# Per-schedule tables for the expert, normalise and routing pieces, with a tighter schedule for rounds without edge steps

A Trainium2 kernel in raw Bass, reviewed for correctness before it was run.

## The reference

~~~python
import numpy as np
import jax
import jax.numpy as jnp
def _softmax(x, axis=-1):
    return jax.nn.softmax(x, axis=axis)
def _gelu(x):
    return jax.nn.gelu(x, approximate=True)
def _silu(x):
    return jax.nn.silu(x)
def _sigmoid(x):
    return jax.nn.sigmoid(x)
def _layernorm(x, axis=-1, eps=1e-05):
    m = jnp.mean(x, axis=axis, keepdims=True)
    v = jnp.var(x, axis=axis, keepdims=True)
    return (x - m) / jnp.sqrt(v + eps)
def _scatter_add(tgt, idx, src, axis=0):
    return tgt.at[idx].add(src)
def _segment_sum(src, seg, n):
    return jax.ops.segment_sum(src, seg, n)
kernel_name = 'mk_gps_d1_gnn_r8_88e38e'
def setup_inputs(seed: int=0):
    np.random.seed(seed)
    _w = jnp.asarray
    def _rec_inputs():
        import jax
        import jax.numpy as jnp
        _gk = jax.random.key(seed)
        x = -0.0003713 + 1 * jax.random.normal(jax.random.fold_in(_gk, 1), (6250, 256), jnp.float32)
        src = jax.random.randint(jax.random.fold_in(_gk, 2), (200000,), 0, 6250, jnp.int32)
        dst = jnp.minimum((6250 * jax.random.uniform(jax.random.fold_in(_gk, 3), (200000,)) ** 2.0).astype(jnp.int32), 49999)
        _o = jnp.argsort(dst, stable=True)
        src = src[_o]
        dst = dst[_o]
        return (x, src, dst)
    x, src, dst = _rec_inputs()
    def _L0_gnn_setup():
        import jax, jax.numpy as jnp
        import numpy as np
        N_NODES = 6250
        N_EDGES = 100000
        D = 256
        key = jax.random.key(seed)
        k_x, k_e, k_w1, k_w2 = jax.random.split(key, 4)
        x = jax.random.normal(k_x, (N_NODES, D), dtype=jnp.float32)
        edge_index = jax.random.randint(k_e, (2, N_EDGES), 0, N_NODES, dtype=jnp.int64)
        W1 = jax.random.normal(k_w1, (D, D // 2), dtype=jnp.float32) * (1.0 / np.sqrt(D))
        b1 = jnp.zeros((D // 2,), dtype=jnp.float32)
        W2 = jax.random.normal(k_w2, (D // 2, 1), dtype=jnp.float32) * (1.0 / np.sqrt(D // 2))
        b2 = jnp.zeros((1,), dtype=jnp.float32)
        return {'x': x, 'edge_index': edge_index, 'W1': W1, 'b1': b1, 'W2': W2, 'b2': b2}
    _L0_gnn_all = _L0_gnn_setup()
    _L0_gnn_in = {k: v for k, v in _L0_gnn_all.items() if k in ('W1', 'b1', 'W2', 'b2')}
    del _L0_gnn_all
    def _L0_mix_setup():
        import jax, jax.numpy as jnp
        import numpy as np
        HEADS = 8
        EPS = 1e-05
        def _ln(t, w, b, headc):
            m = jnp.mean(t, axis=-1, keepdims=True)
            d = t - m
            std = jnp.sqrt(jnp.sum(d * d, axis=-1, keepdims=True) / (headc - 1))
            return w * (d / (std + EPS)) + b
        key = jax.random.key(seed)
        B, N, C = (32, 512, 256)
        headc = C // HEADS
        x = jax.random.normal(key, (B, N, C), dtype=jnp.float32)
        return {'x': x, 'kln_weight': jnp.ones((HEADS, 1, headc), dtype=jnp.float32), 'kln_bias': jnp.zeros((HEADS, 1, headc), dtype=jnp.float32), 'vln_weight': jnp.ones((HEADS, 1, headc), dtype=jnp.float32), 'vln_bias': jnp.zeros((HEADS, 1, headc), dtype=jnp.float32)}
    _L0_mix_all = _L0_mix_setup()
    _L0_mix_in = {k: v for k, v in _L0_mix_all.items() if k in ('kln_weight', 'kln_bias', 'vln_weight', 'vln_bias')}
    del _L0_mix_all
    def _L0_ffn_setup():
        import jax, jax.numpy as jnp
        import numpy as np
        E, D, H, TOP_K = (6, 256, 256, 2)
        ROUTER_H = D // 2
        key = jax.random.key(seed)
        ks = jax.random.split(key, 12)
        s = 1.0 / np.sqrt(D)
        sh = 1.0 / np.sqrt(H)
        sr = 1.0 / np.sqrt(ROUTER_H)
        return {'features': jax.random.normal(ks[0], (8, 512, D), dtype=jnp.float32), 'router_w1': jax.random.uniform(ks[1], (D, ROUTER_H), jnp.float32, -s, s), 'router_b1': jnp.zeros((ROUTER_H,), jnp.float32), 'router_w2': jax.random.uniform(ks[2], (ROUTER_H, E), jnp.float32, -sr, sr), 'router_b2': jnp.zeros((E,), jnp.float32), 'expert_w1': jax.random.uniform(ks[3], (E, D, H), jnp.float32, -s, s), 'expert_b1': jnp.zeros((E, H), jnp.float32), 'expert_w2': jax.random.uniform(ks[4], (E, H, H), jnp.float32, -sh, sh), 'expert_b2': jnp.zeros((E, H), jnp.float32), 'expert_w3': jax.random.uniform(ks[5], (E, H, D), jnp.float32, -sh, sh), 'expert_b3': jnp.zeros((E, D), jnp.float32)}
    _L0_ffn_all = _L0_ffn_setup()
    _L0_ffn_in = {k: v for k, v in _L0_ffn_all.items() if k in ('router_w1', 'router_b1', 'router_w2', 'router_b2', 'expert_w1', 'expert_b1', 'expert_w2', 'expert_b2', 'expert_w3', 'expert_b3')}
    del _L0_ffn_all
    return {'x': x, 'src': src, 'dst': dst, 'L0_gnn_W1': _L0_gnn_in['W1'], 'L0_gnn_b1': _L0_gnn_in['b1'], 'L0_gnn_W2': _L0_gnn_in['W2'], 'L0_gnn_b2': _L0_gnn_in['b2'], 'L0_mix_kln_weight': _L0_mix_in['kln_weight'], 'L0_mix_kln_bias': _L0_mix_in['kln_bias'], 'L0_mix_vln_weight': _L0_mix_in['vln_weight'], 'L0_mix_vln_bias': _L0_mix_in['vln_bias'], 'L0_ffn_router_w1': _L0_ffn_in['router_w1'], 'L0_ffn_router_b1': _L0_ffn_in['router_b1'], 'L0_ffn_router_w2': _L0_ffn_in['router_w2'], 'L0_ffn_router_b2': _L0_ffn_in['router_b2'], 'L0_ffn_expert_w1': _L0_ffn_in['expert_w1'], 'L0_ffn_expert_b1': _L0_ffn_in['expert_b1'], 'L0_ffn_expert_w2': _L0_ffn_in['expert_w2'], 'L0_ffn_expert_b2': _L0_ffn_in['expert_b2'], 'L0_ffn_expert_w3': _L0_ffn_in['expert_w3'], 'L0_ffn_expert_b3': _L0_ffn_in['expert_b3']}
def reference(x, src, dst, L0_gnn_W1, L0_gnn_b1, L0_gnn_W2, L0_gnn_b2, L0_mix_kln_weight, L0_mix_kln_bias, L0_mix_vln_weight, L0_mix_vln_bias, L0_ffn_router_w1, L0_ffn_router_b1, L0_ffn_router_w2, L0_ffn_router_b2, L0_ffn_expert_w1, L0_ffn_expert_b1, L0_ffn_expert_w2, L0_ffn_expert_b2, L0_ffn_expert_w3, L0_ffn_expert_b3):
    import jax
    import jax.numpy as jnp
    def _L0_gnn_ref(x, edge_index, W1, b1, W2, b2):
        import jax, jax.numpy as jnp
        import numpy as np
        N_NODES = 6250
        N_EDGES = 100000
        D = 256
        row, col = (edge_index[0], edge_index[1])
        neigh = x[col]
        h = jax.nn.relu(neigh @ W1 + b1)
        w = jax.nn.sigmoid(h @ W2 + b2)
        num = jax.ops.segment_sum(neigh * w, row, num_segments=N_NODES)
        den = jax.ops.segment_sum(w, row, num_segments=N_NODES)
        out = jnp.where(den > 0, num / jnp.maximum(den, 1e-12), 0.0)
        return out
    def _L0_mix_ref(x, kln_weight, kln_bias, vln_weight, vln_bias):
        import jax, jax.numpy as jnp
        import numpy as np
        HEADS = 8
        EPS = 1e-05
        def _ln(t, w, b, headc):
            m = jnp.mean(t, axis=-1, keepdims=True)
            d = t - m
            std = jnp.sqrt(jnp.sum(d * d, axis=-1, keepdims=True) / (headc - 1))
            return w * (d / (std + EPS)) + b
        B, N, C = x.shape
        headc = C // HEADS
        qkv = x.reshape(B, N, HEADS, headc).transpose(0, 2, 1, 3)
        k = _ln(qkv, kln_weight, kln_bias, headc)
        v = _ln(qkv, vln_weight, vln_bias, headc)
        kv = jnp.einsum('bhnd,bhne->bhde', k, v) / N
        out = jnp.einsum('bhnd,bhde->bhne', qkv, kv)
        out = out.transpose(0, 2, 1, 3).reshape(B, N, C)
        return out + x
    def _L0_ffn_ref(features, router_w1, router_b1, router_w2, router_b2, expert_w1, expert_b1, expert_w2, expert_b2, expert_w3, expert_b3):
        import jax, jax.numpy as jnp
        import numpy as np
        E, D, H, TOP_K = (6, 256, 256, 2)
        ROUTER_H = D // 2
        rh = jax.nn.relu(features @ router_w1 + router_b1)
        expert_logits = jax.nn.softmax(rh @ router_w2 + router_b2, axis=-1)
        top_w, top_i = jax.lax.top_k(expert_logits, TOP_K)
        routing_weights = jax.nn.softmax(top_w, axis=-1)
        h1 = jax.nn.relu(jnp.einsum('bsd,edh->bseh', features, expert_w1) + expert_b1)
        h2 = jax.nn.relu(jnp.einsum('bseh,ehf->bsef', h1, expert_w2) + expert_b2)
        expert_out = jnp.einsum('bsef,efo->bseo', h2, expert_w3) + expert_b3
        sel = jnp.take_along_axis(expert_out, top_i[:, :, :, None], axis=2)
        combined = jnp.sum(sel * routing_weights[..., None], axis=2)
        return combined
    edge_index = jnp.stack([src, dst])
    xn = _layernorm(x, axis=-1)
    x = x + _L0_gnn_ref(xn, edge_index, L0_gnn_W1, L0_gnn_b1, L0_gnn_W2, L0_gnn_b2) + _L0_mix_ref(xn[None], L0_mix_kln_weight, L0_mix_kln_bias, L0_mix_vln_weight, L0_mix_vln_bias)[0]
    x = x + _L0_ffn_ref(_layernorm(x, axis=-1)[None], L0_ffn_router_w1, L0_ffn_router_b1, L0_ffn_router_w2, L0_ffn_router_b2, L0_ffn_expert_w1, L0_ffn_expert_b1, L0_ffn_expert_w2, L0_ffn_expert_b2, L0_ffn_expert_w3, L0_ffn_expert_b3)[0]
    return x
_drawn_inputs = setup_inputs
def setup_inputs(seed=0):
    import zlib
    import numpy as np
    out = dict(_drawn_inputs(seed))
    spreads = {'L0_gnn_b1': (0.0, 2.0),
     'L0_mix_kln_weight': (1.0, 0.2),
     'L0_mix_kln_bias': (0.0, 0.459),
     'L0_mix_vln_weight': (1.0, 0.2),
     'L0_mix_vln_bias': (0.0, 0.457),
     'L0_ffn_router_b1': (0.0, 0.626),
     'L0_ffn_router_b2': (0.0, 0.412),
     'L0_ffn_expert_b1': (0.0, 0.8),
     'L0_ffn_expert_b2': (0.0, 0.8),
     'L0_ffn_expert_b3': (0.0, 0.33)}
    factors = {'L0_gnn_W1': 3.075,
     'L0_gnn_W2': 3.003,
     'L0_ffn_expert_w1': 3.374,
     'L0_ffn_expert_w2': 2.885}
    for name, (base, spread) in spreads.items():
        noise = np.random.default_rng([zlib.crc32(name.encode()), seed]).standard_normal(out[name].shape)
        drawn = base * np.exp(spread * noise) if base else spread * noise
        out[name] = jnp.asarray(drawn.astype(out[name].dtype))
    for name, factor in factors.items():
        out[name] = (out[name] * factor).astype(out[name].dtype)
    return out
~~~

## The kernel before

This version passed the check below.

Parts that the change does not touch are left out, as marked.

~~~python
from contextlib import ExitStack
import numpy as np
import concourse.bass as bass
from concourse import mybir
ALU = mybir.AluOpType
ACT = mybir.ActivationFunctionType
AX = mybir.AxisListType
F32 = mybir.dt.float32
I32 = mybir.dt.int32
U32 = mybir.dt.uint32
P = 128
NODES, DIM = 6250, 256
EDGES = 200000
HID = 128
HEADS = 8
HEAD_DIM = DIM // HEADS
EXPERTS = 6
HALVES = DIM // P
LN_EPS = 1e-5
HEAD_EPS = 1e-5
BLOCKS = -(-NODES // P)
LAST_ROWS = NODES - (BLOCKS - 1) * P
ROW = DIM + 1
LEVELS = 18
COLS = -(-EDGES // P**2) * P
HALF = 2**LEVELS // P // 2
TAIL = COLS - HALF
TURNED = 7
LAG = 2
STATS_AFTER = ((2, 0), (3, 0))
FRONT_FIRST = (1, 6)
FRONT_AT = {(8, 6): (6, 7), (9, 6): (7, 9), (10, 6): (9, 10), (11, 10): (10, 11), (11, 6): (11, 13), (12, 11): (13, 14),
            (12, 6): (14, 15), (13, 12): (15, 16), (13, 6): (16, 18), (14, 13): (18, 19), (14, 6): (19, 20), (15, 14): (20, 22)}
FRONT_END = ((15, 6), (16, 15), (16, 6))
GATED_AT = {(17, 16): (0, 24), (17, 6): (24, 49)}
MIX_AT = {(18, 17): (0, 5), (18, 6): (5, 8)}
MIX_AFTER = {2: 8, 8: 9, 14: 10, 20: 11, 26: 12}
MIX_FIRST = 8
MIX_TILES = 4
MIX_BATCHES = -(-BLOCKS // MIX_TILES)
Y_SLOTS = 4
LOAD_ROWS = 125
LOAD_COLS = EDGES // LOAD_ROWS
DST_BITS = 13
DST_MASK = 2**DST_BITS - 1
BLOCK_SHIFT = DST_BITS + 7
KEY_BASE = 0x38000000
PAD_KEY = float(np.array([KEY_BASE | (BLOCKS * P) << DST_BITS], np.int32).view(np.float32)[0])
CHUNKS = -(-EDGES // P)
TILES = COLS // P
GROUP = 16
GROUPS_PER_BLOCK = 2
STEPS_PER_BLOCK = GROUP * GROUPS_PER_BLOCK
STEPS = STEPS_PER_BLOCK * BLOCKS
assert STEPS >= CHUNKS
SHARED = 2
SHARED_AT = BLOCKS + 1
CUT_ROUNDS = -(-(CHUNKS + BLOCKS - 1) // STEPS_PER_BLOCK)
CUT_STEPS = CUT_ROUNDS * STEPS_PER_BLOCK
assert COLS >= CUT_STEPS + STEPS_PER_BLOCK and COLS >= STEPS + STEPS_PER_BLOCK
PLACES = 8
SUM_BANKS = 4
assert STEPS_PER_BLOCK % SUM_BANKS == 0
BANK = 512
PICKS = 3
RUNS = ((0, 4), (4, 8), (8, 12), (12, GROUP))
def expert_places(first, second, third, gates, bias, begin):
    return dict(first=first, second=second, third=third, add=[at + 1 for at in third], gates=gates, bias=bias, begin=begin)
BESIDE = expert_places([5 * e for e in range(EXPERTS)], [5 * e + 2 for e in range(EXPERTS)], [5 * e + 4 for e in range(EXPERTS)], 1, 2, 3)
ALONE = expert_places([0, 3, 8, 13, 18, 23], [5, 10, 15, 20, 25, 28], [11, 16, 21, 26, 29, 30], 0, 2, 3)
NORM_AT, ROOT_AT = 6, 12
NORM_PIECES = 10
TURN_AT, ROUTER_AT, LOGITS_AT = 18, 20, 22
PEAK_AT, PROBS_AT, TOP_AT, INDEX_AT, SHARE_AT, MOVE_AT, SPREAD_AT = 24, 26, 27, 28, 29, 30, 31
for places in (BESIDE, ALONE):
    assert places["first"][-1] < MOVE_AT and places["begin"] < places["add"][0] and places["add"][-1] <= SPREAD_AT < STEPS_PER_BLOCK
def splits(level):
    return level not in (TURNED, LEVELS - 1, LEVELS)
def exchanges_before(level, bit):
    return level * (level - 1) // 2 + level - 1 - bit
def has_lone(bit, half):
    return distance(bit) >= P and bit >= TURNED and half == (bit < LEVELS - 1)
def stored_pairs(bit, half):
    if half == 0:
        return 0, HALF
    return HALF, COLS if bit < TURNED or distance(bit) < P else HALF + TAIL // (2 * P) * 2 * P
def instructions(level, bit, half):
    if bit == LEVELS - 1:
# ... lines 89 to 102 left out
def gps_layer(nc, a, out, y_table, kept_keys):
    with ExitStack() as ctx:
        def sb(name, shape, dt=F32):
            return ctx.enter_context(nc.sbuf_tensor(name, shape, dt))
        def sem(name):
            return ctx.enter_context(nc.semaphore(name))
# ... lines 109 to 120 left out
        N_FIELDS = 6
# ... lines 122 to 211 left out
        turned = ctx.enter_context(nc.psum_tensor("turned", [P, 4 * BANK], F32))
        front = ctx.enter_context(nc.psum_tensor("front", [P, 4 * BANK], F32))
# ... lines 214 to 249 left out
        S = {name: sem(name) for name in names}
# ... lines 251 to 256 left out
        N_CONSTS = 16
        SPREAD_LINKS = 3
        N_SMALL = 13
        N_MIX_LOADS = 6
        FULL = BLOCKS - 1
        PAIRS = FULL // 2
        TABLE_PARTS = ((0, P), (P, HALF), (HALF, COLS))
        X_PARTS = ((0, 21), (21, BLOCKS))
        N_NORM, N_ROUTE = 8, 10
        FFN_LINKS = N_NORM + N_ROUTE
# ... lines 267 to 284 left out
        def _(sp):
# ... lines 286 to 301 left out
            with nc.allow_non_contiguous_dma(reason="biases and head weights with the feature on the partition, once"):
                for bias, name in ((b1, "L0_ffn_expert_b1"), (b2, "L0_ffn_expert_b2")):
                    for h in range(HALVES):
                        sp.dma_start(bias[:, :, h], a[name][:, h * P:(h + 1) * P].rearrange("e p -> p e")).then_inc(S["small_loaded"], 16)
                for t, name in ((k_col_w, "kln_weight"), (k_col_b, "kln_bias")):
                    for h in range(HALVES):
# ... lines 308 to 341 left out
        def _(pool):
# ... lines 343 to 379 left out
            pool.wait_ge(S["pool_step"], n + 1)
            nc.gpsimd.tensor_tensor(centre[:, :], centre[:, :], ident[:, :], ALU.add).then_inc(S["consts"], 1)
            pool.nop().then_inc(S["zed_ready"], 1)
            for part, (at, to) in enumerate(X_PARTS):
                mean, variance, scale, shift = x_mean_var[:, at:to, 0], x_mean_var[:, at:to, 1], x_rstd[:, at:to], x_bias[:, at:to]
                links = n + 3 * part
                pool.wait_ge(S["x_stats_ready"], to)
                nc.gpsimd.tensor_scalar(shift, variance, LN_EPS, None, ALU.add).then_inc(S["pool_step"], 1)
                pool.wait_ge(S["pool_step"], links + 2)
                nc.gpsimd.tensor_tensor(scale, shift, minus_half[:, at:to], ALU.pow).then_inc(S["pool_step"], 1)
# ... lines 390 to 393 left out
            n += 7
            def spread(u, tiles, first):
                links = first + SPREAD_LINKS * u
                heads = tiles * HEADS
# ... lines 398 to 403 left out
                pool.wait_ge(S["pool_step"], links + 1)
                nc.gpsimd.tensor_tensor(std_eps[:, 0:heads], std[:, 0:heads], head_eps[:, 0:heads], ALU.add).then_inc(S["pool_step"], 1)
                pool.wait_ge(S["pool_step"], links + 2)
                nc.gpsimd.tensor_tensor(over_std[:, 0:heads], std_eps[:, 0:heads], minus_one[:, 0:heads], ALU.pow).then_inc(S["pool_step"], 1)
# ... lines 408 to 427 left out
            pool.wait_ge(S["pool_step"], n + 4)
            nc.gpsimd.tensor_tensor(kv_b, kv_b, z_row, ALU.add).then_inc(S["pool_step"], 1)
            pool.wait_ge(S["pool_step"], n + 5)
            for h in range(HALVES):
# ... lines 432 to 434 left out
            pool.wait_ge(S["pool_step"], n + 5 + 3 * HALVES)
            nc.gpsimd.tensor_tensor(kv_a, kv_a, kv_b, ALU.add).then_inc(S["pool_step"], 1)
            pool.wait_ge(S["pool_step"], n + 6 + 3 * HALVES)
            nc.gpsimd.tensor_tensor(kv_a, kv_a, z_row, ALU.add).then_inc(S["pool_step"], 1)
            pool.wait_ge(S["pool_step"], n + 7 + 3 * HALVES)
            nc.gpsimd.tensor_tensor(kv_a, kv_a, same_head[:, :].unsqueeze(1).broadcast_to([P, HALVES, P]),
# ... lines 441 to 444 left out
            nc.gpsimd.tensor_tensor(kv[:, :, :], kv_a, ident[:, :].unsqueeze(1).broadcast_to([P, HALVES, P]),
                                    ALU.add).then_inc(S["kv_final"], 1)
            pool.wait_ge(S["kv_final"], 1)
            for s in range(Y_SLOTS):
                pool.wait_ge(y_stored[s], 16 * (FULL // Y_SLOTS + (s == 0)))
            nc.gpsimd.memset(acc_mem[:, :], 0.0).then_inc(S["acc_zeroed"], 1)
            def gather_round(i, staged_before):
                for g in range(GROUPS_PER_BLOCK):
                    pool.wait_ge(S["idx_staged"], GROUPS_PER_BLOCK * i + g + 1 + staged_before)
                    for start, end in RUNS:
                        pool.wait_ge(S["sum_ps"], STEPS_PER_BLOCK * i + g * GROUP + end + STEPS_PER_BLOCK - GROUP)
                        pool.nop().then_inc(S["slot_free"], 1)
                        for slot in range(start, end):
# ... lines 458 to 476 left out
        def _(act):
# ... lines 478 to 481 left out
            act.wait_ge(S["x_norm"], 1)
            def norm(u, tiles):
                act.wait_ge(S["xT_ps"], u)
                for s in range(tiles):
# ... lines 486 to 497 left out
            def front_round(u):
# ... lines 499 to 502 left out
                act.wait_ge(S["hid_ps"], u + 1)
                nc.scalar.activation(hid[:, 0:tiles * P], ps_hid[:, 0:tiles * P], ACT.Relu, bias=gnn_b1[:, 0:1]).then_inc(S["hid_ready"], 1)
                following = not isinstance(u, int) or u + 1 <= PAIRS
                if following:
# ... lines 507 to 525 left out
            def finish_front():
                act.wait_ge(S["z_summed"], 1 + PAIRS + 1)
                nc.scalar.activation(kv_a, ps_z[:, :, 0:P], ACT.Copy).then_inc(S["z_copied"], 1)
                nc.scalar.activation(z_sum, ps_z[:, :, P], ACT.Copy).then_inc(S["z_copied"], 1)
                nc.scalar.activation(gate, ps_logit, ACT.Sigmoid, bias=gnn_b2[:, 0:1]).then_inc(S["gate_ready"], 1)
                act.wait_ge(S["z_row_ps"], HALVES)
                nc.scalar.activation(z_row, ps_z_row, ACT.Copy).then_inc(S["z_row_ready"], 1)
# ... lines 533 to 570 left out
            def stage(i, t, g):
                at = slice(g * GROUP, (g + 1) * GROUP)
                act.wait_ge(S["sum_ps"], STEPS_PER_BLOCK * i + GROUP * (g + 1))
                nc.scalar.activation(step_idx[:, at], step_dst[:, bass.ds(STEPS_PER_BLOCK * t + GROUP * g, GROUP)],
                                     ACT.Copy).then_inc(S["idx_staged"], 1)
            def relu(m, slot, ps_done, ps, sb_t, bias, ready):
                act.wait_ge(ps_done, m + 1)
                for h in range(HALVES):
                    nc.scalar.activation(sb_t[:, slot % 2, h, :], ps[:, h, :], ACT.Relu, bias=bias[:, slot, h:h + 1]).then_inc(ready, 1)
            def act_round(i, t, n, steps, experts, lead, mixing=False):
                places = BESIDE if steps else ALONE
                for j in range(STEPS_PER_BLOCK):
# ... lines 583 to 585 left out
                        stage(i, t, 1)
                    if steps and j == GROUP + 2:
                        stage(i + 1, t + 1, 0)
                    if experts and j == places["gates"]:
                        act.wait_ge(S["gatesT_ps"], n + 1)
                        nc.scalar.activation(gates_T, ps_gates_T, ACT.Copy).then_inc(S["gatesT_ready"], 1)
                    if experts and j in places["first"]:
                        e = places["first"].index(j)
                        relu(EXPERTS * n + e, e, S["h1_ps"], ps_h1, h1_T, b1, S["h1_ready"])
                    if experts and j in places["second"]:
                        e = places["second"].index(j)
                        relu(EXPERTS * n + e, e, S["h2_ps"], ps_h2, h2_T, b2, S["h2_ready"])
                    if lead and j == ROOT_AT:
                        act.wait_ge(S["x2_var"], n + 2)
                        nc.scalar.activation(rstd[:, 1:2], mean_var[:, 1:2], ACT.Sqrt, bias=ln_eps[:, 0:1]).then_inc(S["x2_std"], 1)
                    if lead and j == TURN_AT:
                        act.wait_ge(S["x2T_ps"], n + 2)
                        nc.scalar.activation(next_T, ps_x2T, ACT.Copy).then_inc(S["x2T_ready"], 1)
                    if lead and j == ROUTER_AT:
                        act.wait_ge(S["router_ps"], n + 2)
                        nc.scalar.activation(router_hid, ps_router, ACT.Relu, bias=router_b1[:, 0:1]).then_inc(S["router_ready"], 1)
                    if lead and j == PEAK_AT:
                        act.wait_ge(S["logit_max_ready"], n + 2)
                        nc.scalar.activation(exp_l[:, :], ps_l, ACT.Exp, bias=logit_max[:, 0:1],
                                             accum_out=exp_sum[:, 0:1]).then_inc(S["exp_ready"], 1)
                    if lead and j == MOVE_AT:
                        act.wait_ge(S["x2T_ready"], n + 2)
                        nc.scalar.activation(this_T, next_T, ACT.Copy).then_inc(S["this_ready"], 1)
                    if lead and j == TOP_AT:
                        act.wait_ge(S["top_diff_ready"], n + 2)
                        nc.scalar.activation(top_w[:, 1:2], top_w[:, 0:1], ACT.Exp).then_inc(S["top_exp_ready"], 1)
            keep_rel(0)
            stage(0, 0, 0)
            act.wait_ge(S["places_ps"], 1)
            act.wait_ge(S["chunk_step"], 16)
            nc.scalar.activation(step_acc, front[0:1, 0:COLS], ACT.Copy).then_inc(S["places_ready"], 1)
            keep_rel(1)
            keep_rel(2)
            act_round(0, 0, -2, True, False, False, mixing=True)
            act_round(1, 1, -1, True, False, True)
            with nc.scalar.Fori(2, BLOCKS) as i:
# ... lines 627 to 648 left out
        def _(pe):
            pe.nop().then_inc(S["z_summed"], 1)
            pe.nop().then_inc(S["sum_ps"], STEPS_PER_BLOCK)
            pe.wait_ge(S["consts"], N_CONSTS)
            pe.wait_ge(S["small_loaded"], 16 * N_SMALL)
# ... lines 654 to 708 left out
            def mix(batch):
# ... lines 710 to 719 left out
                last.then_inc(S["mix_ps"], 1)
            def turn(level, bit):
                held = keys[exchanges_before(level, bit) % 2]
                for half in range(2):
# ... lines 724 to 752 left out
            def step(i, j, marked_before):
                slot, group = j % GROUP, j // GROUP
                for start, end in RUNS:
                    if slot == start:
                        pe.wait_ge(S["onehot_ready"], STEPS_PER_BLOCK * i + group * GROUP + end + marked_before)
                pe.wait_ge(S["sum_added"], STEPS_PER_BLOCK * i + j + 1)
                pe.wait_ge(rows_in[slot], 16 * (GROUPS_PER_BLOCK * i + group + 1))
                nc.tensor.matmul(ps_sum[j % SUM_BANKS], onehot[:, j, :], gathered[:, slot, :], start=True,
# ... lines 761 to 785 left out
            def pe_round(i, n, steps, experts, lead, mixing=False, marked_before=0):
                places = BESIDE if steps else ALONE
                for j in range(STEPS_PER_BLOCK):
# ... lines 789 to 792 left out
                    if experts and j == places["gates"]:
                        pe.wait_ge(S["gates_ready"], n + 1)
                        nc.tensor.transpose(ps_gates_T, gates[:, :], ident[:, :]).then_inc(S["gatesT_ps"], 1)
                    if experts and j == places["bias"]:
                        pe.wait_ge(S["gatesT_ready"], n + 1)
                        nc.tensor.matmul(ps_b3, gates_T, b3[:, :], start=True, stop=True).then_inc(S["b3_ps"], 1)
                    if experts and j in places["first"]:
                        first_layer(n, places["first"].index(j))
                    if experts and j in places["second"]:
                        second_layer(EXPERTS * n + places["second"].index(j), places["second"].index(j))
                    if experts and j in places["third"]:
                        third_layer(EXPERTS * n + places["third"].index(j), places["third"].index(j))
                    if lead and j == TURN_AT:
                        pe.wait_ge(S["x2_norm"], n + 2)
                        pe.wait_ge(S["y_begun"], n + 1)
                        for h in range(HALVES):
                            last = nc.tensor.transpose(ps_x2T[:, h, :], xn2[:, h * P:(h + 1) * P], ident[:, :])
                        last.then_inc(S["x2T_ps"], 1)
                    if lead and j == ROUTER_AT:
                        pe.wait_ge(S["x2T_ready"], n + 2)
                        for h in range(HALVES):
                            last = nc.tensor.matmul(ps_router, router_w1[:, h, :], next_T[:, h, :], start=(h == 0), stop=(h == 1))
                        last.then_inc(S["router_ps"], 1)
                    if lead and j == LOGITS_AT:
                        pe.wait_ge(S["router_ready"], n + 2)
                        nc.tensor.matmul(ps_l, router_hid, router_w2[:, :], start=True, stop=False)
                        nc.tensor.matmul(ps_l, ones[0:1, :], router_b2[:, :], start=False, stop=True).then_inc(S["logits_ps"], 1)
            pe.wait_ge(S["places_ready"], 1)
            pe.wait_ge(S["flag_step"], 7)
            pe_round(0, -2, True, False, False, mixing=True)
            pe.wait_ge(S["mix_done"], MIX_BATCHES)
            pe_round(1, -1, True, False, True)
            pe.wait_ge(S["weights_loaded"], 16 * 3 * EXPERTS)
            with nc.tensor.Fori(2, BLOCKS) as i:
                pe_round(i, i - 2, True, True, True)
            pe_round(None, BLOCKS - 2, False, True, True)
            pe_round(None, BLOCKS - 1, False, True, False)
            pe.wait_ge(S["flag_ready"], 1)
            with nc.tensor.If(pe.value_load(late_flag[:, :], min_val=0, max_val=1)):
                pe.wait_ge(S["sum_added"], SUM_BANKS + STEPS)
                pe.wait_ge(S["ey_added"], 1 + EXPERTS * BLOCKS)
                pe.wait_ge(S["below_ready"], 4)
                for n, (which, at) in enumerate(((0, 0), (0, 1), (1, 1))):
# ... lines 836 to 869 left out
        def _(dve):
# ... lines 871 to 879 left out
            dve.wait_ge(S["key_step"], 3)
            nc.vector.tensor_scalar(sign[:, 0:1], row_odd[:, :], -2.0, 1.0, ALU.mult, ALU.add).then_inc(S["key_step"], 1)
            nc.vector.tensor_scalar(sign[:, 1:2], row_odd[:, :], 2.0, -1.0, ALU.mult, ALU.add).then_inc(S["key_step"], 1)
            dve.wait_ge(S["edges_loaded"], 32)
            nc.vector.tensor_scalar(src_in[0:LOAD_ROWS, :], src_in[0:LOAD_ROWS, :], DST_BITS, KEY_BASE, ALU.logical_shift_left,
# ... lines 885 to 903 left out
            def exchange(level, bit, half):
# ... lines 905 to 923 left out
                else:
                    runs = lower.shape[1]
                    for r in range(min(runs, len(negated))):
# ... lines 927 to 929 left out
                        for t in range(2):
                            nc.vector.scalar_tensor_tensor(outs[t][:, pick_runs, :], pair[1 - n], -1.0, pair[n], ALU.mult,
                                                           ops[t]).then_inc(sorted_half[t if both else half], 1)
                if has_lone(bit, half):
                    if first and level >= LEVELS - 1:
# ... lines 935 to 948 left out
            def fields(part):
                at, to = TABLE_PARTS[part]
                dve.wait_ge(S["sorted_turned"], 1 if to <= HALF else 2)
                bits = turned[:, at:to].bitcast(I32)
                nc.vector.tensor_scalar(step_dst[:, at:to].bitcast(I32), bits, DST_MASK, None, ALU.bitwise_and).then_inc(S["fields_ready"], 1)
# ... lines 954 to 972 left out
            nc.vector.tensor_tensor(straddles, last_block_of, first_block, ALU.is_gt).then_inc(S["chunk_step"], 1)
            nc.vector.scalar_tensor_tensor(to_shared, shared_no, float(SHARED_AT), first_block, ALU.add, ALU.subtract).then_inc(S["chunk_step"], 1)
            nc.vector.tensor_tensor(span, last_node, first_node, ALU.subtract).then_inc(S["chunk_step"], 1)
            dve.wait_ge(S["chunk_step"], 9)
            nc.vector.tensor_tensor(shift, to_shared, straddles, ALU.mult).then_inc(S["chunk_step"], 1)
            nc.vector.tensor_tensor(low, first_lane, straddles, ALU.mult).then_inc(S["chunk_step"], 1)
            dve.wait_ge(S["chunk_step"], 11)
            nc.vector.tensor_tensor(to_shared, shift, first_block, ALU.add).then_inc(S["chunk_step"], 1)
            dve.wait_ge(S["chunk_step"], 12)
            nc.vector.tensor_scalar(place, to_shared, float(ROW), None, ALU.mult).then_inc(S["place_ready"], 1)
# ... lines 983 to 987 left out
            dve.wait_ge(S["chunk_step"], 13)
            nc.vector.tensor_tensor(share_low, share_low, low.unsqueeze(2).broadcast_to([P, TILES, BLOCKS]),
                                    ALU.mult).then_inc(S["chunk_step"], 1)
            dve.wait_ge(S["chunk_step"], 15)
            nc.vector.tensor_reduce(row_sums[:, BLOCKS:2 * BLOCKS + 1], begun.rearrange("p c b -> p b c"), AX.X, ALU.add).then_inc(S["marks_ready"], 1)
            dve.wait_ge(S["chunk_step"], 16)
            nc.vector.tensor_reduce(row_sums[:, 0:BLOCKS], share_low.rearrange("p c b -> p b c"), AX.X, ALU.add).then_inc(S["marks_ready"], 1)
            fields(1)
            fields(2)
            def check_chunks():
                dve.wait_ge(S["marks_ps"], 1)
                nc.vector.tensor_scalar(is_earlier[:, :], ps_share_low, edge_no[:, 0:1], None, ALU.is_le).then_inc(S["flag_step"], 1)
                for n, after_step in enumerate((STEPS_PER_BLOCK + NORM_AT + 2, NORM_AT + 3)):
                    nc.vector.tensor_scalar(unfit[:, n * BLOCKS:(n + 1) * BLOCKS], lane[0:1, 0:BLOCKS], float(STEPS_PER_BLOCK),
                                            float(after_step), ALU.mult, ALU.add).then_inc(S["flag_step"], 1)
                dve.wait_ge(S["flag_step"], 3)
                nc.vector.tensor_scalar(is_later[:, 1:BLOCKS + 1], is_earlier[:, :], -1.0, 1.0, ALU.mult, ALU.add).then_inc(S["flag_step"], 1)
                for n, beyond in enumerate((ALU.is_gt, ALU.is_lt)):
                    limit = unfit[:, n * BLOCKS:(n + 1) * BLOCKS]
                    nc.vector.tensor_tensor(limit, ps_begun[0:1, 0:BLOCKS], limit, beyond).then_inc(S["flag_step"], 1)
                nc.vector.tensor_copy(unfit[:, 2 * BLOCKS:2 * BLOCKS + 1], ps_begun[0:1, BLOCKS:BLOCKS + 1]).then_inc(S["flag_step"], 1)
                dve.wait_ge(S["flag_step"], 7)
                nc.vector.tensor_reduce(unfit[:, 2 * BLOCKS + 1:2 * BLOCKS + 2], unfit[:, 0:2 * BLOCKS + 1], AX.X, ALU.max).then_inc(S["flag_step"], 1)
                dve.wait_ge(S["flag_step"], 8)
                nc.vector.tensor_scalar(late_flag[:, :], unfit[:, 2 * BLOCKS + 1:2 * BLOCKS + 2], 1.0, None, ALU.min).then_inc(S["flag_ready"], 1)
                dve.wait_ge(S["flag_ready"], 1)
            def mark(first, step, at, count):
                dve.wait_ge(S["sum_ps"], first + count)
                nc.vector.tensor_tensor(onehot[:, at:at + count, :], lane[:, :].unsqueeze(1).broadcast_to([P, count, P]),
                                        step_rel[:, bass.ds(step, count)].unsqueeze(2).broadcast_to([P, count, P]),
# ... lines 1018 to 1021 left out
            def add_sums(i, j):
# ... lines 1023 to 1025 left out
                dve.wait_ge(S["sum_added"], at + SUM_BANKS)
                dve.wait_ge(S["sum_ps"], at + 1 + STEPS_PER_BLOCK)
                nc.vector.tensor_tensor(sums, sums, ps_sum[j % SUM_BANKS], ALU.add).then_inc(S["sum_added"], 1)
            def shared_sums(b):
                return acc_mem[:, bass.ds(SHARED_AT * ROW + ROW * (b & (SHARED - 1)), ROW)]
            def normalise(n, b, steps, piece):
                links = FFN_LINKS * n + piece + 1
                own = acc_mem[:, bass.ds(ROW * b, ROW)]
                if piece == 0:
                    dve.wait_ge(S["sum_added"], SUM_BANKS + steps)
                    nc.vector.scalar_tensor_tensor(own, shared_sums(b + 1), is_later[:, bass.ds(b, 1)], own, ALU.mult, ALU.add).then_inc(S["ffn_step"], 1)
                    dve.wait_ge(S["ffn_step"], links)
                    dve.nop().then_inc(S["ffn_pass"], 1)
                if piece == 1:
                    dve.wait_ge(S["sum_added"], SUM_BANKS + steps)
                    dve.nop().then_inc(S["ffn_pass"], 1)
                    nc.vector.tensor_copy(shared_sums(b + 1), is_later[:, 0:1].broadcast_to([P, ROW])).then_inc(S["ffn_step"], 1)
                    nc.vector.scalar_tensor_tensor(own, shared_sums(b), is_earlier[:, bass.ds(b, 1)], own, ALU.mult, ALU.add).then_inc(S["ffn_step"], 1)
                    dve.wait_ge(S["ffn_step"], links + 1)
                    dve.nop().then_inc(S["ffn_pass"], 1)
                if piece == 2:
                    dve.wait_ge(S["sum_added"], SUM_BANKS + steps)
                    nc.vector.tensor_scalar(den[:, 0:1], acc_mem[:, bass.ds(ROW * b + DIM, 1)], 1e-12, None, ALU.max).then_inc(S["ffn_step"], 1)
                    dve.wait_ge(S["ffn_step"], links + 1)
                    dve.nop().then_inc(S["ffn_pass"], 1)
                if piece == 3:
                    nc.vector.reciprocal(den[:, 1:2], den[:, 0:1]).then_inc(S["ffn_step"], 1)
                if piece == 4:
                    dve.wait_ge(S["ffn_step"], links)
                    dve.wait_ge(S["sum_added"], SUM_BANKS + steps)
                    nc.vector.scalar_tensor_tensor(x2, acc_mem[:, bass.ds(ROW * b, DIM)], den[:, 1:2], base[:, b, :], ALU.mult,
                                                   ALU.add).then_inc(S["ffn_step"], 1)
                    dve.wait_ge(S["ffn_step"], links + 1)
                    dve.nop().then_inc(S["ffn_pass"], 1)
                if piece == 5:
                    nc.vector.bn_stats(stats[:, :], x2).then_inc(S["ffn_step"], 1)
                if piece == 6:
                    dve.wait_ge(S["ffn_step"], links)
                    dve.nop().then_inc(S["ffn_pass"], 1)
                    nc.vector.bn_aggr(mean_var[:, :], stats[:, :]).then_inc(S["x2_var"], 1)
                if piece == 8:
                    dve.wait_ge(S["x2_std"], n + 1)
                    nc.vector.reciprocal(rstd[:, 0:1], rstd[:, 1:2]).then_inc(S["ffn_step"], 1)
                if piece == 9:
                    dve.wait_ge(S["ffn_step"], FFN_LINKS * n + N_NORM)
                    nc.vector.tensor_scalar(xn2, x2, mean_var[:, 0:1], rstd[:, 0:1], ALU.subtract, ALU.mult).then_inc(S["x2_norm"], 1)
            def route(n, j):
                links = FFN_LINKS * n + N_NORM
                if j == PEAK_AT:
                    dve.wait_ge(S["logits_ps"], n + 1)
                    nc.vector.tensor_reduce(logit_max[:, :], ps_l, AX.X, ALU.max, negate=True).then_inc(S["logit_max_ready"], 1)
                if j == PROBS_AT:
                    dve.wait_ge(S["exp_ready"], n + 1)
                    nc.vector.reciprocal(exp_sum[:, 1:2], exp_sum[:, 0:1]).then_inc(S["ffn_step"], 1)
                    dve.wait_ge(S["ffn_step"], links + 1)
                    nc.vector.tensor_scalar(probs[:, 0:EXPERTS], exp_l[:, :], exp_sum[:, 1:2], None, ALU.mult).then_inc(S["ffn_step"], 1)
                if j == TOP_AT:
                    dve.wait_ge(S["ffn_step"], links + 2)
                    dve.nop().then_inc(S["ffn_pass"], 1)
                    nc.vector.max(top[:, :], probs[:, :]).then_inc(S["ffn_step"], 1)
                    dve.wait_ge(S["ffn_step"], links + 3)
                    nc.vector.tensor_tensor(top_w[:, 0:1], top[:, 1:2], top[:, 0:1], ALU.subtract).then_inc(S["top_diff_ready"], 1)
                    nc.vector.max_index(top_i[:, :], top[:, :], probs[:, :]).then_inc(S["ffn_step"], 1)
                if j == INDEX_AT:
                    dve.wait_ge(S["ffn_step"], links + 4)
                    nc.vector.tensor_copy(top_f[:, :], top_i[:, 0:2]).then_inc(S["ffn_step"], 1)
                if j == SHARE_AT:
                    dve.wait_ge(S["top_exp_ready"], n + 1)
                    nc.vector.tensor_scalar(top_w[:, 2:3], top_w[:, 1:2], 1.0, None, ALU.add).then_inc(S["ffn_step"], 1)
                    dve.wait_ge(S["ffn_step"], links + 6)
                    nc.vector.reciprocal(top_w[:, 3:4], top_w[:, 2:3]).then_inc(S["ffn_step"], 1)
                if j == SHARE_AT + 1:
                    dve.wait_ge(S["ffn_step"], links + 7)
                    nc.vector.tensor_tensor(top_w[:, 0:1], top_w[:, 1:2], top_w[:, 3:4], ALU.mult).then_inc(S["ffn_step"], 1)
                if j == SPREAD_AT:
                    dve.wait_ge(S["ffn_step"], links + 8)
                    nc.vector.tensor_scalar(gate_1[:, :], lane[:, 0:EXPERTS], top_f[:, 0:1], top_w[:, 3:4], ALU.is_equal,
                                            ALU.mult).then_inc(S["ffn_step"], 1)
                    nc.vector.tensor_scalar(gate_2[:, :], lane[:, 0:EXPERTS], top_f[:, 1:2], top_w[:, 0:1], ALU.is_equal,
                                            ALU.mult).then_inc(S["ffn_step"], 1)
                    dve.wait_ge(S["ffn_step"], links + N_ROUTE)
                    nc.vector.tensor_tensor(gates[:, :], gate_1[:, :], gate_2[:, :], ALU.add).then_inc(S["gates_ready"], 1)
            def dve_round(i, t, n, block_at, steps, experts, lead, all_steps=STEPS):
                places = BESIDE if steps else ALONE
                for j in range(STEPS_PER_BLOCK):
                    if steps:
                        for start, end in RUNS:
# ... lines 1113 to 1117 left out
                        add_sums(i, j)
                    if experts and j == places["begin"]:
                        dve.wait_ge(S["row_stored"], 1 + 16 * n)
                        dve.wait_ge(S["b3_ps"], n + 1)
                        nc.vector.tensor_tensor(y_acc, x2, ps_b3, ALU.add).then_inc(S["y_begun"], 1)
                        dve.wait_ge(S["y_begun"], n + 1)
                    if experts and j in places["add"]:
                        e = places["add"].index(j)
                        m = EXPERTS * n + e
                        dve.wait_ge(S["ey_added"], m + 1)
                        dve.wait_ge(S["ey_ps"], m + 1)
                        nc.vector.scalar_tensor_tensor(y_acc, ps_y, gates[:, e:e + 1], y_acc, ALU.mult, ALU.add).then_inc(S["ey_added"], 1)
                    if lead and NORM_AT <= j < NORM_AT + NORM_PIECES:
                        normalise(n + 1, block_at, STEPS_PER_BLOCK * i + j + 1 if steps else all_steps, j - NORM_AT)
                    if lead:
                        route(n + 1, j)
            dve.wait_ge(S["rel_ready"], 1)
            dve.wait_ge(S["kept_stored"], 16)
            dve.wait_ge(S["marks_ready"], 2)
            mark(0, 0, 0, GROUP)
            check_chunks()
            dve.wait_ge(S["rel_ready"], len(TABLE_PARTS))
            dve.wait_ge(S["places_ready"], 1)
            dve.wait_ge(S["acc_zeroed"], 1)
            dve_round(0, 0, -2, None, True, False, False)
            dve.wait_ge(S["mix_done"], MIX_BATCHES)
            dve_round(1, 1, -1, 0, True, False, True)
            with nc.vector.Fori(2, BLOCKS) as i:
# ... lines 1146 to 1148 left out
            with nc.vector.If(dve.value_load(late_flag[:, :], min_val=0, max_val=1)):
                dve.wait_ge(S["kept_loaded"], 16)
                dve.wait_ge(S["sum_ps"], STEPS + STEPS_PER_BLOCK)
                bits = ordered[:, 0:COLS].bitcast(I32)
                nc.vector.tensor_scalar(dst_of_edge.bitcast(I32), bits, DST_MASK, None, ALU.bitwise_and).then_inc(S["cut_fields_ready"], 1)
# ... lines 1154 to 1157 left out
                for n, lane_of in enumerate((P - 1, 0)):
# ... lines 1159 to 1162 left out
                    dve.wait_ge(S["below_ready"], 2 * n + 1)
                    nc.vector.tensor_reduce(below[:, n, :], cut, AX.X, ALU.add).then_inc(S["below_ready"], 1)
                dve.wait_ge(S["counts_ps"], 1)
                nc.vector.tensor_copy(counts[:, 0:3], ps_counts[:, 0:3]).then_inc(S["counts_ready"], 1)
# ... lines 1167 to 1170 left out
                nc.vector.scalar_tensor_tensor(counts[:, 6:7], last_block[:, :], 2.0 * COLS, counts[:, 5:6], ALU.mult,
                                               ALU.add).then_inc(S["counts_ready"], 1)
                dve.wait_ge(S["counts_ready"], 4)
                nc.vector.tensor_scalar(chunk_w, ones[0:BLOCKS, :], counts[:, 6:7], None, ALU.mult).then_inc(S["past_ready"], 1)
# ... lines 1175 to 1179 left out
                dve.wait_ge(S["steps_ps"], 1)
                nc.vector.tensor_tensor(chunk_of_step, turned[:, 0:CUT_STEPS], step_no, ALU.add).then_inc(S["chunk_ready"], 1)
                dve.wait_ge(S["chunk_ready"], 1)
                picks = 0
# ... lines 1184 to 1203 left out
INPUTS = ["x", "src", "dst", "L0_gnn_W1", "L0_gnn_b1", "L0_gnn_W2", "L0_gnn_b2", "L0_mix_kln_weight", "L0_mix_kln_bias",
          "L0_mix_vln_weight", "L0_mix_vln_bias", "L0_ffn_router_w1", "L0_ffn_router_b1", "L0_ffn_router_w2", "L0_ffn_router_b2",
          "L0_ffn_expert_w1", "L0_ffn_expert_b1", "L0_ffn_expert_w2", "L0_ffn_expert_b2", "L0_ffn_expert_w3", "L0_ffn_expert_b3"]
def kernel(**inputs):
# ... lines 1208 to 1211 left out
    for name in INPUTS:
        arrays[f"in_{name}"] = np.ascontiguousarray(inputs[name])
        shape, dt = arrays[f"in_{name}"].shape, mybir.dt.from_np(arrays[f"in_{name}"].dtype)
        aps[name] = nc.dram_tensor(f"in_{name}", shape, dt, kind="ExternalInput").ap()
    out = nc.dram_tensor("out_rows", (NODES, DIM), F32, kind="ExternalOutput").ap()
    y_table = nc.dram_tensor("gated_rows", (BLOCKS * P, ROW), F32, kind="Internal").ap()
    kept_keys = nc.dram_tensor("kept_keys", (P, COLS), F32, kind="Internal").ap()
# ... lines 1219 to 1222 left out
~~~

## The change

The positions of the normalise, transpose, router and gate pieces were global constants shared by every round. The change moves them into the two schedule tables, so `BESIDE` keeps its old positions while `ALONE`, used when no edge steps run, gets its own. In `ALONE` the next block's chain starts at position 0 and the expert layers are packed closer. Gates for the next block are then ready by position 24 instead of 31, which shortens the tail.

~~~diff
--- before.py
+++ after.py
@@ -63,18 +63,20 @@
 assert STEPS_PER_BLOCK % SUM_BANKS == 0
 BANK = 512
 PICKS = 3
 RUNS = ((0, 4), (4, 8), (8, 12), (12, GROUP))
-def expert_places(first, second, third, gates, bias, begin):
-    return dict(first=first, second=second, third=third, add=[at + 1 for at in third], gates=gates, bias=bias, begin=begin)
-BESIDE = expert_places([5 * e for e in range(EXPERTS)], [5 * e + 2 for e in range(EXPERTS)], [5 * e + 4 for e in range(EXPERTS)], 1, 2, 3)
-ALONE = expert_places([0, 3, 8, 13, 18, 23], [5, 10, 15, 20, 25, 28], [11, 16, 21, 26, 29, 30], 0, 2, 3)
-NORM_AT, ROOT_AT = 6, 12
 NORM_PIECES = 10
-TURN_AT, ROUTER_AT, LOGITS_AT = 18, 20, 22
-PEAK_AT, PROBS_AT, TOP_AT, INDEX_AT, SHARE_AT, MOVE_AT, SPREAD_AT = 24, 26, 27, 28, 29, 30, 31
-for places in (BESIDE, ALONE):
-    assert places["first"][-1] < MOVE_AT and places["begin"] < places["add"][0] and places["add"][-1] <= SPREAD_AT < STEPS_PER_BLOCK
+def pieces(first, second, third, **others):
+    places = dict(first=first, second=second, third=third, add=[at + 1 for at in third], **others)
+    assert first[-1] < places["move"] and places["begin"] < places["add"][0]
+    assert max(places["add"][-1], places["share"] + 1) <= places["spread"] < STEPS_PER_BLOCK
+    return places
+BESIDE = pieces([5 * e for e in range(EXPERTS)], [5 * e + 2 for e in range(EXPERTS)], [5 * e + 4 for e in range(EXPERTS)],
+                gates=1, bias=2, begin=3, norm=6, root=12, turn=18, router=20, logits=22, peak=24, probs=26, top=27, index=28,
+                share=29, move=30, spread=31)
+ALONE = pieces([0, 1, 4, 8, 12, 16], [2, 5, 9, 13, 17, 20], [6, 10, 14, 18, 21, 23],
+               gates=3, bias=4, begin=5, norm=0, root=7, turn=10, router=12, logits=14, peak=16, probs=18, top=19, index=20,
+               share=21, move=17, spread=24)
 def splits(level):
     return level not in (TURNED, LEVELS - 1, LEVELS)
 def exchanges_before(level, bit):
     return level * (level - 1) // 2 + level - 1 - bit
@@ -594,25 +596,25 @@
                         relu(EXPERTS * n + e, e, S["h1_ps"], ps_h1, h1_T, b1, S["h1_ready"])
                     if experts and j in places["second"]:
                         e = places["second"].index(j)
                         relu(EXPERTS * n + e, e, S["h2_ps"], ps_h2, h2_T, b2, S["h2_ready"])
-                    if lead and j == ROOT_AT:
+                    if lead and j == places["root"]:
                         act.wait_ge(S["x2_var"], n + 2)
                         nc.scalar.activation(rstd[:, 1:2], mean_var[:, 1:2], ACT.Sqrt, bias=ln_eps[:, 0:1]).then_inc(S["x2_std"], 1)
-                    if lead and j == TURN_AT:
+                    if lead and j == places["turn"]:
                         act.wait_ge(S["x2T_ps"], n + 2)
                         nc.scalar.activation(next_T, ps_x2T, ACT.Copy).then_inc(S["x2T_ready"], 1)
-                    if lead and j == ROUTER_AT:
+                    if lead and j == places["router"]:
                         act.wait_ge(S["router_ps"], n + 2)
                         nc.scalar.activation(router_hid, ps_router, ACT.Relu, bias=router_b1[:, 0:1]).then_inc(S["router_ready"], 1)
-                    if lead and j == PEAK_AT:
+                    if lead and j == places["peak"]:
                         act.wait_ge(S["logit_max_ready"], n + 2)
                         nc.scalar.activation(exp_l[:, :], ps_l, ACT.Exp, bias=logit_max[:, 0:1],
                                              accum_out=exp_sum[:, 0:1]).then_inc(S["exp_ready"], 1)
-                    if lead and j == MOVE_AT:
+                    if lead and j == places["move"]:
                         act.wait_ge(S["x2T_ready"], n + 2)
                         nc.scalar.activation(this_T, next_T, ACT.Copy).then_inc(S["this_ready"], 1)
-                    if lead and j == TOP_AT:
+                    if lead and j == places["top"]:
                         act.wait_ge(S["top_diff_ready"], n + 2)
                         nc.scalar.activation(top_w[:, 1:2], top_w[:, 0:1], ACT.Exp).then_inc(S["top_exp_ready"], 1)
             keep_rel(0)
             stage(0, 0, 0)
@@ -801,20 +803,20 @@
                     if experts and j in places["second"]:
                         second_layer(EXPERTS * n + places["second"].index(j), places["second"].index(j))
                     if experts and j in places["third"]:
                         third_layer(EXPERTS * n + places["third"].index(j), places["third"].index(j))
-                    if lead and j == TURN_AT:
+                    if lead and j == places["turn"]:
                         pe.wait_ge(S["x2_norm"], n + 2)
                         pe.wait_ge(S["y_begun"], n + 1)
                         for h in range(HALVES):
                             last = nc.tensor.transpose(ps_x2T[:, h, :], xn2[:, h * P:(h + 1) * P], ident[:, :])
                         last.then_inc(S["x2T_ps"], 1)
-                    if lead and j == ROUTER_AT:
+                    if lead and j == places["router"]:
                         pe.wait_ge(S["x2T_ready"], n + 2)
                         for h in range(HALVES):
                             last = nc.tensor.matmul(ps_router, router_w1[:, h, :], next_T[:, h, :], start=(h == 0), stop=(h == 1))
                         last.then_inc(S["router_ps"], 1)
-                    if lead and j == LOGITS_AT:
+                    if lead and j == places["logits"]:
                         pe.wait_ge(S["router_ready"], n + 2)
                         nc.tensor.matmul(ps_l, router_hid, router_w2[:, :], start=True, stop=False)
                         nc.tensor.matmul(ps_l, ones[0:1, :], router_b2[:, :], start=False, stop=True).then_inc(S["logits_ps"], 1)
             pe.wait_ge(S["places_ready"], 1)
@@ -996,9 +998,9 @@
             fields(2)
             def check_chunks():
                 dve.wait_ge(S["marks_ps"], 1)
                 nc.vector.tensor_scalar(is_earlier[:, :], ps_share_low, edge_no[:, 0:1], None, ALU.is_le).then_inc(S["flag_step"], 1)
-                for n, after_step in enumerate((STEPS_PER_BLOCK + NORM_AT + 2, NORM_AT + 3)):
+                for n, after_step in enumerate((STEPS_PER_BLOCK + BESIDE["norm"] + 2, BESIDE["norm"] + 3)):
                     nc.vector.tensor_scalar(unfit[:, n * BLOCKS:(n + 1) * BLOCKS], lane[0:1, 0:BLOCKS], float(STEPS_PER_BLOCK),
                                             float(after_step), ALU.mult, ALU.add).then_inc(S["flag_step"], 1)
                 dve.wait_ge(S["flag_step"], 3)
                 nc.vector.tensor_scalar(is_later[:, 1:BLOCKS + 1], is_earlier[:, :], -1.0, 1.0, ALU.mult, ALU.add).then_inc(S["flag_step"], 1)
@@ -1068,37 +1070,37 @@
                     nc.vector.reciprocal(rstd[:, 0:1], rstd[:, 1:2]).then_inc(S["ffn_step"], 1)
                 if piece == 9:
                     dve.wait_ge(S["ffn_step"], FFN_LINKS * n + N_NORM)
                     nc.vector.tensor_scalar(xn2, x2, mean_var[:, 0:1], rstd[:, 0:1], ALU.subtract, ALU.mult).then_inc(S["x2_norm"], 1)
-            def route(n, j):
+            def route(n, j, places):
                 links = FFN_LINKS * n + N_NORM
-                if j == PEAK_AT:
+                if j == places["peak"]:
                     dve.wait_ge(S["logits_ps"], n + 1)
                     nc.vector.tensor_reduce(logit_max[:, :], ps_l, AX.X, ALU.max, negate=True).then_inc(S["logit_max_ready"], 1)
-                if j == PROBS_AT:
+                if j == places["probs"]:
                     dve.wait_ge(S["exp_ready"], n + 1)
                     nc.vector.reciprocal(exp_sum[:, 1:2], exp_sum[:, 0:1]).then_inc(S["ffn_step"], 1)
                     dve.wait_ge(S["ffn_step"], links + 1)
                     nc.vector.tensor_scalar(probs[:, 0:EXPERTS], exp_l[:, :], exp_sum[:, 1:2], None, ALU.mult).then_inc(S["ffn_step"], 1)
-                if j == TOP_AT:
+                if j == places["top"]:
                     dve.wait_ge(S["ffn_step"], links + 2)
                     dve.nop().then_inc(S["ffn_pass"], 1)
                     nc.vector.max(top[:, :], probs[:, :]).then_inc(S["ffn_step"], 1)
                     dve.wait_ge(S["ffn_step"], links + 3)
                     nc.vector.tensor_tensor(top_w[:, 0:1], top[:, 1:2], top[:, 0:1], ALU.subtract).then_inc(S["top_diff_ready"], 1)
                     nc.vector.max_index(top_i[:, :], top[:, :], probs[:, :]).then_inc(S["ffn_step"], 1)
-                if j == INDEX_AT:
+                if j == places["index"]:
                     dve.wait_ge(S["ffn_step"], links + 4)
                     nc.vector.tensor_copy(top_f[:, :], top_i[:, 0:2]).then_inc(S["ffn_step"], 1)
-                if j == SHARE_AT:
+                if j == places["share"]:
                     dve.wait_ge(S["top_exp_ready"], n + 1)
                     nc.vector.tensor_scalar(top_w[:, 2:3], top_w[:, 1:2], 1.0, None, ALU.add).then_inc(S["ffn_step"], 1)
                     dve.wait_ge(S["ffn_step"], links + 6)
                     nc.vector.reciprocal(top_w[:, 3:4], top_w[:, 2:3]).then_inc(S["ffn_step"], 1)
-                if j == SHARE_AT + 1:
+                if j == places["share"] + 1:
                     dve.wait_ge(S["ffn_step"], links + 7)
                     nc.vector.tensor_tensor(top_w[:, 0:1], top_w[:, 1:2], top_w[:, 3:4], ALU.mult).then_inc(S["ffn_step"], 1)
-                if j == SPREAD_AT:
+                if j == places["spread"]:
                     dve.wait_ge(S["ffn_step"], links + 8)
                     nc.vector.tensor_scalar(gate_1[:, :], lane[:, 0:EXPERTS], top_f[:, 0:1], top_w[:, 3:4], ALU.is_equal,
                                             ALU.mult).then_inc(S["ffn_step"], 1)
                     nc.vector.tensor_scalar(gate_2[:, :], lane[:, 0:EXPERTS], top_f[:, 1:2], top_w[:, 0:1], ALU.is_equal,
@@ -1126,12 +1128,12 @@
                         m = EXPERTS * n + e
                         dve.wait_ge(S["ey_added"], m + 1)
                         dve.wait_ge(S["ey_ps"], m + 1)
                         nc.vector.scalar_tensor_tensor(y_acc, ps_y, gates[:, e:e + 1], y_acc, ALU.mult, ALU.add).then_inc(S["ey_added"], 1)
-                    if lead and NORM_AT <= j < NORM_AT + NORM_PIECES:
-                        normalise(n + 1, block_at, STEPS_PER_BLOCK * i + j + 1 if steps else all_steps, j - NORM_AT)
+                    if lead and places["norm"] <= j < places["norm"] + NORM_PIECES:
+                        normalise(n + 1, block_at, STEPS_PER_BLOCK * i + j + 1 if steps else all_steps, j - places["norm"])
                     if lead:
-                        route(n + 1, j)
+                        route(n + 1, j, places)
             dve.wait_ge(S["rel_ready"], 1)
             dve.wait_ge(S["kept_stored"], 16)
             dve.wait_ge(S["marks_ready"], 2)
             mark(0, 0, 0, GROUP)
~~~

## The check

The check is the build for the chip, then a run in the instruction-level simulator with its race detector on. The run must end, and the outputs must be finite and agree with the reference within bounds. The ways it can end:

A. it passes
B. a data race: two accesses to the same memory (SBUF, PSUM or DRAM) that nothing orders, a PSUM bank conflict among them
C. a semaphore race: a wait that different increments can meet, or an increment or clear that is not ordered with a wait and can change what the wait sees
D. deadlock or hang: instructions wait on each other for ever, whether the build finds the cycle, the simulator stops, or the run times out
E. NaN or inf turns up in an output or on the way
F. wrong values: finite, but they differ from the reference by more than the check allows
G. a read of memory that was never written or still holds another tile's data, or an access out of bounds
H. the build refuses the kernel: no space, an operand or instruction that the hardware rules do not allow, or a check of the builder such as low-precision accumulation
I. the chip stops the program with an error

## The review, before the run

`BESIDE` keeps every old number (norm 6, root 12, turn 18, through spread 31). Rounds with edge steps are therefore unchanged, and `check_chunks` still uses 6 through `BESIDE["norm"]`. What changes is any round with `steps=False`. On the visible path these are n = 47 (`experts` and `lead`) and n = 48 (`experts` only), with BLOCKS = 49.

**Expert pipeline in ALONE.** The relative order of first, second and third layers is the same as before: f0 f1 s0 f2 s1 t0 f3 s2 t1 f4 s3 t2 f5 s4 t3 s5 t4 t5.
- `h1_T` slot reuse: the relu for f2 (4) follows the relu for s0 (2), f3 (8) follows s1 (5), and f5 (16) follows s3 (13). Safe.
- `h2_T` slot reuse: s2 (9) follows t0 (6) in PE order, and s5 (20) follows t3 (18). Safe.

**Waits, n = 47.**
- Gates at PE 3 lead to ACT 3, then bias at PE 4, then begin at DVE 5.
- `x2_var` at DVE 6 feeds root at ACT 7, which feeds piece 8 at DVE 8.
- `x2_norm` at DVE 9 feeds turn at PE 10, then ACT 10, router at PE/ACT 12, and logits at PE 14.
- Peak at DVE 16 feeds ACT 16, then probs at 18, top at 19, share at 21 and spread at 24.

Every wait points to an earlier or equal position, with the producer placed before it, so there is no cycle.

**Counts.** Normalise still adds 8 to `ffn_step` and routing adds 10, in the same order. The `links` values still match.

**`this_T`.** Move is at ACT 17, after the relu of f5 at 16 has waited on `h1_ps`. PE has finished reading by then.

**`gates`.** The last add and the spread are both at 24. The add comes first in the loop body, and the overwrite waits for `ffn_step` at `links + N_ROUTE`, which the `gate_1` and `gate_2` instructions raise on VectorE after the add, so the old gates are consumed before the overwrite. PE's transpose of the old gates is covered by the wait on `b3_ps` at begin.

**PSUM.** The sequence gates_T, b3, x2T, router, logits stays serial through `gatesT_ready`, `y_begun`, `x2T_ready` and `router_ready`. The views are not shown. One new overlap is ACT reading `ps_h2` for s0 while PE transposes gates at 3, which is harmless unless those two share a bank.

**`x2`, the least trusted place.** It is one unindexed buffer, used inside a hardware loop with a dynamic n, so it cannot rotate. It has two roles in a round with both flags:
- Begin reads it for block n: `nc.vector.tensor_tensor(y_acc, x2, ps_b3, ALU.add)`.
- Normalise piece 4 overwrites it for block n + 1: `nc.vector.scalar_tensor_tensor(x2, acc_mem[...], den[:, 1:2], base[:, b, :], ...)`.

The residual is correct only if begin precedes piece 4. In `BESIDE`, begin is 3 and piece 4 is at 6 + 4 = 10. The old `ALONE` had the same 3 and 10.

In the new `ALONE`, norm=0 puts piece 4 at 0 + 4 = 4, while begin=5. VectorE therefore writes x2 of block 48 at position 4 and reads it as the residual of block 47 at position 5. Experts and gates for block 47 are still its own, because `this_T` and `gates` are replaced later.

Rows 6016 to 6143 thus come out as x2(48) + ffn(47). Block 48 itself is right, since its round has no lead and x2 still holds block 48.

No detector should stop this. Both instructions are on VectorE, and piece 4 is followed by `dve.wait_ge(S["ffn_step"], links + 1)`, so the read is properly ordered after the wrong write. The assertions in `pieces` compare begin with the first add and do not compare it with norm + 4.

The error is the difference between residual rows of unrelated nodes. It is of the order of the outputs themselves on 128 of 6250 rows, too large for any reasonable bound. The values stay finite, because x2 of block 48 already passed through all 128 partitions before. If the late branch reuses `ALONE` with lead, the same fault repeats there.

Chances: A 4%, B 4%, C 1%, D 2%, E 1%, F 86%, G 1%, H 1%, I 0%.

Forecast: F.

## The result

The version gave wrong values.

~~~text
output 0 (6250, 256): relative error 1.873e-01 (under 2e-2 is asked for); farthest at (6095, 49): 9.247711181640625 for -13.700756072998047
~~~

## The repair

A later version passed the same check. Against the failing version:

~~~diff
--- before.py
+++ after.py
@@ -61,26 +61,26 @@
 PLACES = 8
 SUM_BANKS = 4
 assert STEPS_PER_BLOCK % SUM_BANKS == 0
 BANK = 512
 PICKS = 3
 RUNS = ((0, 4), (4, 8), (8, 12), (12, GROUP))
 NORM_PIECES = 10
 def pieces(first, second, third, **others):
     places = dict(first=first, second=second, third=third, add=[at + 1 for at in third], **others)
-    assert first[-1] < places["move"] and places["begin"] < places["add"][0]
+    assert first[-1] < places["move"] and places["begin"] < min(places["add"][0], places["norm"] + 4)
     assert max(places["add"][-1], places["share"] + 1) <= places["spread"] < STEPS_PER_BLOCK
     return places
 BESIDE = pieces([5 * e for e in range(EXPERTS)], [5 * e + 2 for e in range(EXPERTS)], [5 * e + 4 for e in range(EXPERTS)],
                 gates=1, bias=2, begin=3, norm=6, root=12, turn=18, router=20, logits=22, peak=24, probs=26, top=27, index=28,
                 share=29, move=30, spread=31)
 ALONE = pieces([0, 1, 4, 8, 12, 16], [2, 5, 9, 13, 17, 20], [6, 10, 14, 18, 21, 23],
-               gates=3, bias=4, begin=5, norm=0, root=7, turn=10, router=12, logits=14, peak=16, probs=18, top=19, index=20,
+               gates=0, bias=1, begin=2, norm=0, root=7, turn=10, router=12, logits=14, peak=16, probs=18, top=19, index=20,
                share=21, move=17, spread=24)
 def splits(level):
     return level not in (TURNED, LEVELS - 1, LEVELS)
 def exchanges_before(level, bit):
     return level * (level - 1) // 2 + level - 1 - bit
 def has_lone(bit, half):
     return distance(bit) >= P and bit >= TURNED and half == (bit < LEVELS - 1)
 def stored_pairs(bit, half):
     if half == 0:
~~~

## Which parts matter

Each of these was run through the same check:

- only the part of the repair at lines 70 to 70 (from `assert first[-1] < places["move"] and places["begin"] < places["add"][`) of the failing version: was refused by the build ("AssertionError:  /   line 76, in <module>: ALONE = pieces([0, 1, 4, 8, 12, 16], [2, 5, 9, 13, 17, 20], [6, 10, 14, 18, 21, 23], /   line 70, in pieces: assert first[-1] < places["move"] and places["begin"] < min(places["add"][0], places["norm"] + 4)")
- only the part of the repair at lines 77 to 77 (from `gates=3, bias=4, begin=5, norm=0, root=7, turn=10, router=12, logits=1`) of the failing version: passed the check

## Why

**The fault.** The failing version gives `ALONE` the values `begin=5` and `norm=0`. Both pieces use the single buffer `x2`, and both run on VectorE in the order of `j` inside `dve_round`.

- The begin piece reads `x2` as the residual of block n: `nc.vector.tensor_tensor(y_acc, x2, ps_b3, ALU.add)`.
- The normalise piece is called as `normalise(n + 1, ...)`. Its piece 4 overwrites `x2` with the row block of n + 1: `nc.vector.scalar_tensor_tensor(x2, acc_mem[:, bass.ds(ROW * b, DIM)], den[:, 1:2], base[:, b, :], ...)`.

Piece 4 runs at `places["norm"] + 4`. In `BESIDE` that is position 10 and begin is at 3. The old `ALONE` also had begin at 3 and, through the shared `NORM_AT = 6`, piece 4 at 10. The new `ALONE` has piece 4 at 0 + 4 = 4 and begin at 5, so the overwrite comes first.

**Where it shows.** A round needs both `experts` and `lead`, on the `ALONE` table, to go wrong. `pe_round(None, BLOCKS - 2, False, True, True)` is such a round, with n = 49 - 2 = 47. At position 4 VectorE writes `x2` of block 48, and at position 5 it starts `y_acc` from that. The six expert additions that follow still carry block 47's experts and gates, because `move=17` and `spread=24` replace `this_T` and `gates` later. Block 47 therefore comes out as the residual of block 48 plus the expert sum of block 47.

Block 47 covers rows 47 × 128 = 6016 to 6143. The tool's farthest element, (6095, 49), lies in it, at lane 79. Block 48 is processed with `lead` false, so nothing overwrites its `x2` before begin.

The size fits too. If the relative error is a ratio of root sums of squares, swapping unrelated residuals on 128 of 6250 rows gives about √(128/6250) × √2 ≈ 0.20 when the residual dominates the output. The tool reports 1.873e-01. The formula of the metric is not shown, so this is only a consistency check.

No race could be reported for this pair: both instructions are on one engine, and piece 4 is followed by `dve.wait_ge(S["ffn_step"], links + 1)`. The accesses are ordered, in the wrong order. The assertion in `pieces` compared begin only with the first add.

**The repair.** The run of parts decides. Line 77 alone, with `gates=0, bias=1, begin=2`, passes the check. Begin at 2 again precedes piece 4 at 4, and gates and bias move earlier because begin waits for `b3_ps`, which depends on them. This cures the fault: block 47's residual is consumed before it is replaced.

Line 70 alone changes no schedule. It adds `places["norm"] + 4` to the assertion, and the failing table is then refused at import, as the build error for `ALONE` shows. It is a guard against the same mistake and is not needed for right values.

**Not settled.** Besides the relative error, the tool prints one element, the farthest, so no run shows that every wrong row lies in block 47. The body of the late branch is largely left out, and whether it uses `ALONE` with `lead` cannot be read. Moving `norm` later instead of begin earlier should also restore the order; not run.

## On a chip

The same wrong rows would come out on a chip, with no error raised, since both instructions sit on VectorE, a wait on piece 4's own increment stands between them, and program order itself is wrong. This rests on the code and on the Trainium skill's page "TensorE: Matmul & The Clock Gate", which states that VectorE's queue is strictly first-in, first-out.

## The review in hindsight

The forecast and the cause were both right. The deciding step was to list the roles of `x2` in a round with both flags and to compute `norm + 4` against `begin` for all three tables: 10 against 3, 10 against 3, then 4 against 5. The review also saw that the race detector would stay silent, and that the new assertions did not compare these two places. It predicted rows 6016 to 6143, and the tool's farthest element is row 6095.

One sentence is weakly argued. "The values stay finite, because x2 of block 48 already passed through all 128 partitions before" does not carry its conclusion. Block 48 has only 106 real rows, and what lanes 106 to 127 hold in `base` is not visible; `acc_mem` is at least set to 0.0 by a memset before the sums are added. The safer argument is that the passing version also normalises all 128 lanes of block 48. The check did report wrong values and not NaN.

The PSUM paragraph left bank sharing open as well. The run that passed with only line 77 changed reported no conflict in the repaired schedule, which has gates at 0 rather than 3.

## What to carry to other kernels

When a software-pipelined schedule is retimed, list each buffer that one round both reads for block n and overwrites for block n + 1, and compare the two positions with real numbers in every table. Here the two instructions were on one engine with a semaphore wait between them, so they were ordered, though in the wrong order, and the failing run ended with wrong values and no race report. Where a shared constant becomes a value per table, look for orders that held only because of the old constant, and assert them: the assertion on begin and `norm + 4` refused the faulty table at build time.
